# A change to a kernel

A Trainium2 kernel in Tile. Each change is traced through the code before it is run; then its result is given, and at the end why.

## The inputs

From the reference program:

~~~python
kernel_name = 'mk_metaformer_d4_conv_nhwc128_228c95'
~~~

The reference program's inputs, by name, type and shape:

~~~text
x: float32 [4, 64, 128, 128]
L0_conv_k_spec: float32 [1, 8, 16, 9, 2]
L0_conv_k_sw: float32 [1, 8]
L0_conv_k_sb: float32 [8]
L0_conv_q_spec: float32 [1, 8, 16, 9, 2]
L0_conv_q_sw: float32 [1, 8]
L0_conv_q_sb: float32 [8]
L0_conv_v_spec: float32 [1, 8, 16, 9, 2]
L0_conv_v_sw: float32 [1, 8]
L0_conv_v_sb: float32 [8]
L0_conv_p_spec: float32 [8, 1, 32, 17, 2]
L0_conv_p_sw: float32 [8, 1]
L0_conv_p_sb: float32 [1]
L0_conv_m1_spec: float32 [1, 1, 32, 17, 2]
L0_conv_m1_sw: float32 [1, 1]
L0_conv_m1_sb: float32 [1]
L0_conv_m2_spec: float32 [1, 1, 32, 17, 2]
L0_conv_m2_sw: float32 [1, 1]
L0_conv_m2_sb: float32 [1]
L0_conv_n1_g: float32 [1]
L0_conv_n1_b: float32 [1]
L0_conv_an_g: float32 [1]
L0_conv_an_b: float32 [1]
L0_conv_n2_g: float32 [1]
L0_conv_n2_b: float32 [1]
L0_conv_mo_g: float32 [1]
L0_conv_mo_b: float32 [1]
L0_ffn_W: float32 [128, 128]
L0_ffn_V: float32 [128, 128]
L0_ffn_gamma: float32 [128]
L0_ffn_beta: float32 [128]
L1_conv_enc_w: float32 [256, 128]
L1_conv_enc_b: float32 [256]
L1_conv_dec_w: float32 [128, 256]
L1_conv_dec_b: float32 [128]
L1_ffn_router_w: float32 [128, 8]
L1_ffn_router_b: float32 [8]
L1_ffn_expert_w: float32 [8, 128, 128]
L1_ffn_expert_b: float32 [8, 128]
L2_conv_ln_g: float32 [64]
L2_conv_ln_b: float32 [64]
L2_conv_in_proj_w: float32 [256, 64]
L2_conv_conv_w: float32 [128, 1, 4]
L2_conv_conv_b: float32 [128]
L2_conv_x_proj_w: float32 [36, 128]
L2_conv_dt_proj_w: float32 [128, 4]
L2_conv_dt_proj_b: float32 [128]
L2_conv_A_log: float32 [128, 16]
L2_conv_D: float32 [128]
L2_conv_out_proj_w: float32 [64, 128]
L2_conv_fc1_w: float32 [512, 128]
L2_conv_fc1_b: float32 [512]
L2_conv_fc2_w: float32 [128, 512]
L2_conv_fc2_b: float32 [128]
L2_ffn_W: float32 [128, 128]
L2_ffn_V: float32 [128, 128]
L2_ffn_gamma: float32 [128]
L2_ffn_beta: float32 [128]
L3_conv_gcn_weight: float32 [1024, 1024]
L3_conv_gcn_bias: float32 [1024]
L3_conv_gcn_q_w: float32 [256, 1024]
L3_conv_gcn_q_b: float32 [256]
L3_conv_gcn_k_w: float32 [256, 1024]
L3_conv_gcn_k_b: float32 [256]
L3_conv_gcn_v_w: float32 [1024, 1024]
L3_conv_gcn_v_b: float32 [1024]
L3_conv_q_w: float32 [256, 1024]
L3_conv_q_b: float32 [256]
L3_conv_k_w: float32 [256, 1024]
L3_conv_k_b: float32 [256]
L3_conv_v_w: float32 [1024, 1024]
L3_conv_v_b: float32 [1024]
L3_ffn_gate_w: float32 [64, 128]
L3_ffn_gate_b: float32 [64]
L3_ffn_weight1: float32 [64, 129, 512]
L3_ffn_weight2: float32 [64, 513, 128]
~~~

## The kernel

This version passes the check below. Parts that the changes do not touch are left out, as marked.

~~~python
import math
from contextlib import ExitStack
import numpy as np
import concourse.bass as bass
import concourse.tile as tile
from concourse import mybir
from concourse.masks import make_identity
F32 = mybir.dt.float32
I32 = mybir.dt.int32
# ... lines 10 to 15 stand in the diff
PSUM = bass.MemoryType.PSUM
DRAM = bass.MemoryType.DRAM
P = 128
B, H, W, C = 4, 64, 128, 128
NI = B * H
class Env:
    def __init__(self, ctx, tc):
        self.tc, self.nc = tc, tc.nc
        nc = self.nc
        pool = ctx.enter_context(tc.tile_pool(name="env", bufs=1))
        self.cells = pool
        self.scratch = ctx.enter_context(tc.tile_pool(name="scratch", bufs=4))
        self.ident = pool.tile([P, P], F32, name="ident")
        make_identity(nc, self.ident)
        self.mean_w = pool.tile([P, P], F32, name="mean_w")
        nc.vector.memset(self.mean_w, 1.0 / P)
        self.eps5 = pool.tile([P, 1], F32, name="eps5")
        nc.vector.memset(self.eps5, 1e-5)
        self.eps6 = pool.tile([P, 1], F32, name="eps6")
        nc.vector.memset(self.eps6, 1e-6)
def rsqrt(env, out, var, eps):
    nc = env.nc
    p, n = out.shape
    v = env.scratch.tile([P, 32], F32, name="rsqrt_v")[0:p, 0:n]
    t = env.scratch.tile([P, 32], F32, name="rsqrt_t")[0:p, 0:n]
    nc.vector.tensor_scalar(v, var, eps[0:p], None, ALU.add)
    nc.scalar.activation(out, v, AF.Sqrt)
    nc.vector.reciprocal(out, out)
# ... lines 44 to 47 left out
def row_stats(env, pool, x, n, tag):
    nc = env.nc
    st = pool.tile([P, n, 6], F32, name=tag + "_st")
    mv = pool.tile([P, n, 2], F32, name=tag + "_mv")
    for j in range(n):
        nc.vector.bn_stats(st[:, j, :], x[:, j, :])
        nc.vector.bn_aggr(mv[:, j, :], st[:, j, :])
    return mv
def layer_norm(env, pool, y, x, n, eps, tag):
    nc = env.nc
    mv = row_stats(env, pool, x, n, tag)
    rs = pool.tile([P, n], F32, name=tag + "_rs")
    rsqrt(env, rs, mv[:, :, 1], eps)
    for j in range(n):
        nc.vector.tensor_scalar(
            y[:, j, :], x[:, j, :], mv[:, j, 0:1], rs[:, j : j + 1], ALU.subtract, ALU.mult
        )
    return mv, rs
def image_stats(env, pool, psum, mv, n, tag):
    nc = env.nc
    mu = pool.tile([P, n], F32, name=tag + "_mu")
    var = pool.tile([P, n], F32, name=tag + "_var")
    d = pool.tile([P, n], F32, name=tag + "_d")
    ps = psum.tile([P, n], F32, name="stat")
    nc.tensor.matmul(ps, env.mean_w, mv[:, :, 0], start=True, stop=True)
    nc.vector.tensor_copy(mu, ps)
    nc.vector.tensor_sub(d, mv[:, :, 0], mu)
    nc.vector.tensor_mul(d, d, d)
    nc.vector.tensor_add(d, d, mv[:, :, 1])
    ps2 = psum.tile([P, n], F32, name="stat")
    nc.tensor.matmul(ps2, env.mean_w, d, start=True, stop=True)
    nc.vector.tensor_copy(var, ps2)
    return mu, var
def l0_constants():
# ... lines 82 to 85 left out
    th = 2 * np.pi * np.outer(n, kx) / 128
    fx = np.concatenate([np.cos(th), -np.sin(th)], 1) / 128
    k64 = np.arange(-32, 32)
    e = np.einsum("hk,wk->wh", np.exp(2j * np.pi * np.outer(np.arange(64), k64) / 64),
# ... lines 90 to 125 left out
def inverse_dft(nc, sb, psum, l1, l2, n, ex, ey, use):
    for t0 in range(0, n, 4):
        pz = psum.tile([34, 4, W], F32, name="pz")
# ... lines 129 to 133 left out
        pi = psum.tile([P, 4, C], F32, name="pi")
# ... lines 135 to 137 left out
def l0_conv(env, x, out, tscr, prm, cst):
    nc, tc = env.nc, env.tc
    KCH = ((0, 11), (11, 22), (22, 32))
    with ExitStack() as ctx:
        cp = ctx.enter_context(tc.tile_pool(name="l0cst", bufs=1))
# ... lines 143 to 166 left out
        low = [cp.tile([32, P, 34], F32, name="l1_%d" % g) for g in range(2)]
        mix = [cp.tile([P, P], F32, name="at2_%d" % g) for g in range(2)]
        with tc.tile_pool(name="l0modes", bufs=1) as mp:
# ... lines 170 to 181 left out
            with tc.tile_pool(name="l0w", bufs=1) as wp:
# ... lines 183 to 210 left out
                t0 = wp.tile([P, 1], F32, name="t0")
                nc.vector.tensor_copy(dc, sc["p_sb"])
                for h in range(8):
# ... lines 214 to 218 left out
                    pr, pi = p[:, :, :, 0], p[:, :, :, 1]
# ... lines 220 to 237 left out
            for g in range(2):
                i0 = g * P
                with ExitStack() as gctx:
# ... lines 241 to 245 left out
                    with tc.tile_pool(name="l0a", bufs=1) as ap, tc.tile_pool(name="l0b", bufs=2) as bp, tc.tile_pool(
# ... lines 247 to 252 left out
                            xt = bp.tile([P, NB, C], F32, name="xt")
# ... lines 254 to 271 left out
                                p1 = psum.tile([P, 192], F32, name="p1")
# ... lines 273 to 276 left out
                                p2 = psum.tile([64, 8, 64], F32, name="p2")
# ... lines 278 to 292 left out
                    with tc.tile_pool(name="l0a", bufs=1) as ap, tc.tile_pool(name="l0b", bufs=2) as bp, tc.tile_pool(
# ... lines 294 to 318 left out
                                pt = psum.tile([96, 3, P], F32, name="p1")
# ... lines 320 to 324 left out
                            psc = psum.tile([P, P], F32, name="p2")
# ... lines 326 to 350 left out
                            pt = psum.tile([P, P], F32, name="p1")
# ... lines 352 to 374 left out
                            pt = psum.tile([32, 4, P], F32, name="p1")
# ... lines 376 to 378 left out
                        pt = psum.tile([P, P], F32, name="p1")
# ... lines 380 to 382 left out
                        pt = psum.tile([P, P], F32, name="p1")
                        nc.tensor.transpose(pt, ah, env.ident)
                        nc.vector.scalar_tensor_tensor(at2, pt, acol, env.ident, ALU.mult, ALU.add)
        for g in range(2):
            i0 = g * P
            with tc.tile_pool(name="l0y", bufs=1) as yp:
                y = yp.tile([P, P, C], F32, name="y")
                with tc.tile_pool(name="l0t", bufs=1) as tp, tc.tile_pool(name="l0tp", bufs=3, space=PSUM) as psum:
# ... lines 391 to 394 left out
                        pm = psum.tile([P, 4, P], F32, name="pm")
# ... lines 396 to 400 left out
def l0_mixer(env, x, out, i0, y, l1, fx, fy, ex, ey, mw, sc):
    nc, tc = env.nc, env.tc
    NB = 16
    with tc.tile_pool(name="l0m", bufs=2) as sb, tc.tile_pool(name="l0s", bufs=2) as sm, tc.tile_pool(
# ... lines 405 to 409 left out
                p1 = psum.tile([P, 8, 64], F32, name="p1", bufs=1)
# ... lines 411 to 415 left out
                p2 = psum.tile([32, 8, 34], F32, name="p2", bufs=1)
# ... lines 417 to 449 left out
            xt = sb.tile([P, NB, C], F32, name="xt")
# ... lines 451 to 506 left out
def rnn_ffn(env, x, out, w, vt, gamma, beta):
    nc, tc = env.nc, env.tc
    T = H * W
    L, NCH = RNN_L, T // RNN_L
    with tc.tile_pool(name="rc", bufs=1) as cp, tc.tile_pool(name="rw", bufs=3) as sb:
        xn = cp.tile([P, B, T], F32, name="xn")
# ... lines 513 to 517 left out
        bt = cp.tile([P, 1], F32, name="bt")
# ... lines 519 to 521 left out
        st = cp.tile([P, NI // 4, 6], F32, name="st")
        bias = cp.tile([P, 1], F32, name="bias")
        start = cp.tile([P, B, NCH], F32, name="start")
        nc.vector.memset(start, 0.0)
        steps = xn.rearrange("p b (k l) -> p b k l", l=L)
        def inputs(psum, stats):
            for i in range(0, NI, 4):
                xt = sb.tile([P, 4, C], F32, name="xt")
                nc.sync.dma_start(xt, x[i : i + 4].rearrange("t w c -> w t c"))
                ln = sb.tile([P, 4, C], F32, name="ln")
# ... lines 532 to 542 left out
        def step(zp, t, prev, put):
            for b in range(0, B, 2):
                z = zp.tile([P, 2, NCH], F32, name="z")
                nc.tensor.matmul(z, wt, steps[:, b : b + 2, :, t], start=True, stop=prev is None)
                if prev is not None:
                    nc.tensor.matmul(z, vt_sb, prev(b), start=False, stop=True)
                put(z, b)
# ... lines 550 to 557 left out
        with tc.tile_pool(name="rp", bufs=2, space=PSUM) as psum:
# ... lines 559 to 562 left out
            mv = cp.tile([P, 2], F32, name="mv")
# ... lines 564 to 574 left out
        with tc.tile_pool(name="rz", bufs=4, space=PSUM) as zp:
# ... lines 576 to 578 left out
                def put(z, b):
                    if t < L - 1:
                        sigmoid(new[:, b : b + 2, :], z)
                    else:
                        sigmoid(start[:, b : b + 2, 1:NCH], z[:, :, 0 : NCH - 1])
# ... lines 584 to 605 left out
        xv = x.rearrange("(b h) w c -> h w b c", b=B)
        ov = out.rearrange("(b h) w c -> h w b c", b=B)
        with tc.tile_pool(name="rt", bufs=3, space=PSUM) as tp:
            for h in range(H):
                xt = sb.tile([P, B, C], F32, name="xt")
# ... lines 611 to 641 left out
def l1_sort(env, dscr, pk):
    nc, tc = env.nc, env.tc
    n = W * W
    with tc.tile_pool(name="sk", bufs=1) as kp, tc.tile_pool(name="st", bufs=3) as sb:
        for g in range(2):
            key = kp.tile([P, n], F32, name="key")
# ... lines 648 to 692 left out
NSORT = 8192
ROW0 = [n * (2 * W - 1 - n) // 2 for n in range(W)]
SEG, TIES = 256, 64
# ... lines 696 to 718 left out
def l1_ranks(env, dscr, pk, masks, tables):
# ... lines 720 to 723 left out
    with ExitStack() as ctx:
        kp = ctx.enter_context(tc.tile_pool(name="sk", bufs=1))
        mp = ctx.enter_context(tc.tile_pool(name="sm", bufs=3))
        sb = ctx.enter_context(tc.tile_pool(name="sb", bufs=2))
        psum = ctx.enter_context(tc.tile_pool(name="sp", bufs=1, space=PSUM))
# ... lines 729 to 742 left out
        first = kp.tile([P, 2], F32, name="first")
# ... lines 744 to 805 left out
            at = sb.tile([P, NSORT // SEG, 8], U32, name="at")
# ... lines 807 to 821 left out
            cp = sb.tile([P, NSORT // SEG, 8], I32, name="cp")
# ... lines 823 to 894 left out
        tiles = [[keys[0], keys[1]], [keys[2], keys[1]]]
# ... lines 896 to 908 left out
        pm = psum.tile([1, P], F32, name="pm")
# ... lines 910 to 921 left out
    yt = sb.tile([P, n, P], F32, name=tag + "T")
# ... lines 923 to 928 left out
def l1_distances(env, x, dscr):
    nc, tc = env.nc, env.tc
    with tc.tile_pool(name="dc", bufs=1) as cp, tc.tile_pool(name="ds", bufs=3) as sb, tc.tile_pool(
        name="dp", bufs=2, space=PSUM
    ) as psum:
# ... lines 934 to 936 left out
        for i in range(0, NI, 4):
            xt = sb.tile([P, 4, C], F32, name="xt")
            nc.sync.dma_start(xt, x[i : i + 4].rearrange("t w c -> w t c"))
            _, xT = normed_transposed(env, sb, psum, xt, 4, env.eps6, "xl")
# ... lines 941 to 947 left out
            pr = psum.tile([P, 4, P], F32, name="pr")
# ... lines 949 to 954 left out
def l1_layer(env, x, out, dscr, pk, masks, cv, ff, tables):
# ... lines 956 to 958 left out
    NB, E = 8, 8
    with tc.tile_pool(name="ec", bufs=1) as cp, tc.tile_pool(name="es", bufs=2) as sb, tc.tile_pool(
        name="ep", bufs=1, space=PSUM
    ) as psum, tc.tile_pool(name="ep2", bufs=2, space=PSUM) as ps2:
# ... lines 963 to 970 left out
        pm = psum.tile([P, C], F32, name="pl")
# ... lines 972 to 977 left out
        pm = psum.tile([P, C], F32, name="pl")
# ... lines 979 to 996 left out
        for i in range(0, NI, NB):
            xt = sb.tile([P, NB, C], F32, name="xt")
# ... lines 999 to 1001 left out
            half = rt.rearrange("p t m -> p (t m)").bitcast(I16).rearrange("p (t m s) -> p t m s", t=NB, s=2)
            above = sb.tile([P, NB, W], F32, name="above")
# ... lines 1004 to 1006 left out
            _, xT = normed_transposed(env, sb, ps2, xt, NB, env.eps6, "xl")
            nc.vector.tensor_add(xt, xt, cst.unsqueeze(1).to_broadcast([P, NB, C]))
            for j0 in range(0, NB, 4):
                pt = ps2.tile([P, 4, P], F32, name="pt")
                for j in range(4):
                    nc.tensor.matmul(pt[:, j, :], env.ident, below_t[:, j0 + j, :], start=True, stop=False)
                    nc.tensor.matmul(pt[:, j, :], above[:, j0 + j, :], env.ident, start=False, stop=True)
                wT = sb.tile([P, 4, P], F32, name="wT")
                nc.scalar.activation(wT, pt, AF.Ln, scale=1.0 / (W * W))
# ... lines 1016 to 1019 left out
                nc.vector.reciprocal(ws, pw)
# ... lines 1021 to 1024 left out
                nc.scalar.copy(v, pv)
                po = ps2.tile([P, 4, C], F32, name="pv")
                for j in range(4):
                    nc.tensor.matmul(po[:, j, :], wT[:, j, :], v[:, j, :], start=True, stop=True)
                for j in range(4):
                    xj = xt[:, j0 + j, :]
                    nc.vector.scalar_tensor_tensor(xj, po[:, j, :], ws[:, j : j + 1], xj, ALU.mult, ALU.add)
            _, xT = normed_transposed(env, sb, ps2, xt, NB, env.eps5, "xl")
# ... lines 1033 to 1036 left out
            nc.vector.tensor_add(e, pl, rb.unsqueeze(1).to_broadcast([P, NB, E]))
            mx = sb.tile([P, NB], F32, name="mx")
            nc.vector.tensor_reduce(mx, e, AX.X, ALU.max)
            nc.vector.tensor_sub(e, e, mx.unsqueeze(2).to_broadcast([P, NB, E]))
            nc.scalar.activation(e, e, AF.Exp)
            sm = sb.tile([P, NB], F32, name="sm")
            nc.vector.tensor_reduce(sm, e, AX.X, ALU.add)
            nc.vector.reciprocal(sm, sm)
            nc.vector.tensor_mul(e, e, sm.unsqueeze(2).to_broadcast([P, NB, E]))
            ei = e.unsqueeze(3).to_broadcast([P, NB, E, E])
            ej = e.unsqueeze(2).to_broadcast([P, NB, E, E])
# ... lines 1048 to 1051 left out
            nc.vector.tensor_mul(eq, eq, below.unsqueeze(1).to_broadcast([P, NB, E, E]))
# ... lines 1053 to 1056 left out
            nc.vector.scalar_tensor_tensor(g, rk, 1.5, e, ALU.is_lt, ALU.mult)
            nc.vector.tensor_reduce(sm, g, AX.X, ALU.add)
            nc.vector.reciprocal(sm, sm)
            nc.vector.tensor_mul(g, g, sm.unsqueeze(2).to_broadcast([P, NB, E]))
            for j0 in range(0, NB, 4):
                pg = psum.tile([E, 4, P], F32, name="pl")
                for j in range(4):
                    nc.tensor.transpose(pg[:, j, :], g[:, j0 + j, :], env.ident)
                gT = sb.tile([E, 4, P], F32, name="gT")
                nc.scalar.copy(gT, pg)
                pb = psum.tile([P, 4, C], F32, name="pb")
                for j in range(4):
                    nc.tensor.matmul(pb[:, j, :], gT[:, j, :], eb8, start=True, stop=True)
                nc.vector.tensor_add(xt[:, j0 : j0 + 4, :], xt[:, j0 : j0 + 4, :], pb)
                for j in range(j0, j0 + 4):
                    xj = xt[:, j, :]
                    for k in range(0, E, 4):
                        pe = ps2.tile([P, 4, C], F32, name="pv")
                        nc.tensor.matmul(pe, xT[:, j, :], ew[:, k : k + 4, :], start=True, stop=True)
                        for q in range(4):
                            nc.vector.scalar_tensor_tensor(
                                xj, pe[:, q, :], g[:, j, k + q : k + q + 1], xj, ALU.mult, ALU.add
                            )
            nc.gpsimd.dma_start(out[i : i + NB].rearrange("t w c -> w t c"), xt)
# ... lines 1081 to 1093 stand in the diff
            nc.sync.dma_start(t, src)
            return t
        half = cp.tile([P, P], F32, name="half")
        nc.vector.memset(half, 0.0)
        for b in range(2):
            nc.vector.memset(half[b * H : b * H + H, b * H : b * H + H], 1.0 / H)
        win = cp.tile([P, 2 * D], F32, name="win")
        lg = cp.tile([P, 1], F32, name="lg")
        lb = cp.tile([P, 1], F32, name="lb")
        for b in range(2):
            s = slice(b * H, b * H + H)
# ... lines 1105 to 1121 stand in the diff
        nc.scalar.activation(am, am, AF.Exp)
        nc.vector.tensor_scalar(am, am, -1.0, None, ALU.mult)
        dd = load("dd", [P, 1], prm["D"].unsqueeze(1))
        wo = load("wo", [P, H], prm["out_proj_wT"])
        f1 = load("f1", [P, F, P], prm["fc1_wT"].rearrange("c (k f) -> c k f", k=F))
# ... lines 1127 to 1248 stand in the diff
    nc.vector.tensor_reduce(m, e, AX.X, ALU.max)
    nc.vector.tensor_scalar(e, e, m, None, ALU.subtract)
    nc.scalar.activation(e, e, AF.Exp)
    nc.vector.tensor_reduce(m, e, AX.X, ALU.add)
    nc.vector.reciprocal(m, m)
    nc.vector.tensor_scalar(e, e, m, None, ALU.mult)
def l3_conv(env, x, out, prm):
    nc, tc = env.nc, env.tc
    PIX, G, KT, O = 1024, 32, 8, 2
    TOP = 2 * G // 3
    with ExitStack() as ctx:
        cp = ctx.enter_context(tc.tile_pool(name="gc", bufs=1))
        xl = [cp.tile([P, W, C], F32, name="xl%d" % g) for g in range(2)]
        gb = [cp.tile([P, P], F32, name="gb%d" % g) for g in range(2)]
        with ExitStack() as mctx:
            mp = mctx.enter_context(tc.tile_pool(name="gm", bufs=1))
            sb = mctx.enter_context(tc.tile_pool(name="gs", bufs=2))
            psum = mctx.enter_context(tc.tile_pool(name="gp", bufs=2, space=PSUM))
            poolT = mp.tile([P, KT, 2 * P], F32, name="poolT")
            for g in range(2):
                pooled = mp.tile([P, PIX], F32, name="pooled")
                for w0 in range(0, W, 4):
                    xw = xl[g][:, w0 : w0 + 4, :]
                    nc.sync.dma_start(xw, x[g * P : g * P + P, w0 : w0 + 4, :])
                    layer_norm(env, sb, xw, xw, 4, env.eps6, "ln")
                    nc.vector.tensor_reduce(
                        pooled[:, w0 * 8 : w0 * 8 + 32], xw.rearrange("p a (q b) -> p q a b", b=4), AX.XY, ALU.add
                    )
                nc.vector.tensor_scalar(pooled, pooled, 1.0 / 16, None, ALU.mult)
                for k in range(0, KT, 4):
                    pt = psum.tile([P, 4, P], F32, name="pa")
                    for j in range(4):
                        nc.tensor.transpose(pt[:, j, :], pooled[:, (k + j) * P : (k + j + 1) * P], env.ident)
                    nc.scalar.copy(poolT[:, k : k + 4, g * P : g * P + P], pt)
            preT = mp.tile([P, KT, P], F32, name="preT")
# ... lines 1284 to 1286 left out
            def column(name, n):
                t = mp.tile([P, n], F32, name=name)
                nc.sync.dma_start(t, prm[name].rearrange("(k p) -> p k", p=P))
                return t
            def weights(name, o0):
                wt = sb.tile([P, KT, O * P], F32, name="w256")
                nc.sync.dma_start(wt, prm[name].rearrange("(k p) o -> p k o", p=P)[:, :, o0 : o0 + O * P])
                return wt
            def project(name, src, n):
                wt = weights(name + "_wT", 0)
                bias = column(name + "_b", O)
                dst = mp.tile([P, O, n], F32, name=name)
                for o in range(O):
                    ps = psum.tile([P, n], F32, name="pa")
                    for k in range(KT):
                        nc.tensor.matmul(
                            ps, wt[:, k, o * P : o * P + P], src[:, k, :], start=(k == 0), stop=(k == KT - 1)
                        )
                    nc.scalar.activation(dst[:, o, :], ps, AF.Identity, bias=bias[:, o : o + 1])
                return dst
            row = mp.tile([P, PIX], F32, name="row")
            q = project("gcn_q", preT, P)
            k_ = project("gcn_k", preT, P)
            pa = psum.tile([P, P], F32, name="pa")
            for o in range(O):
                nc.tensor.matmul(pa, k_[:, o, :], q[:, o, :], start=(o == 0), stop=(o == O - 1))
            adj = mp.tile([P, G], F32, name="adj")
            for b in range(B):
                s = slice(b * G, b * G + G)
                nc.vector.tensor_copy(adj[s], pa[s, s])
            softmax_rows(env, mp, adj, G, "adj_m")
            below = mp.tile([P, PIX], F32, name="pooled").rearrange("p (i j) -> p i j", i=G)
# ... lines 1319 to 1321 left out
            ai = adj.unsqueeze(2).to_broadcast([P, G, G])
# ... lines 1323 to 1344 left out
            pa = psum.tile([P, P], F32, name="pa")
# ... lines 1346 to 1348 left out
            bias = column("gcn_v_b", KT)
            vT = mp.tile([P, KT, P], F32, name="vT")
            for p in range(KT):
                if p % O == 0:
                    wt = weights("gcn_v_wT", p * P)
                ps = psum.tile([P, P], F32, name="pa")
# ... lines 1355 to 1359 left out
            def wide(src, wname):
                for h in range(0, PIX, O * P):
                    wt = weights(wname, h)
                    ps = psum.tile([P, O * P], F32, name="pw")
# ... lines 1364 to 1369 left out
            bias = column("gcn_bias", KT)
            posT = mp.tile([P, KT, P], F32, name="vT")
            for k in range(KT):
                ps = psum.tile([P, P], F32, name="pa")
# ... lines 1374 to 1376 left out
            key = project("k", poolT, 2 * P)
# ... lines 1378 to 1383 left out
            for g in range(2):
                pa = psum.tile([P, P], F32, name="pa")
# ... lines 1386 to 1398 left out
                pa = psum.tile([P, P], F32, name="pa")
# ... lines 1400 to 1402 left out
                for h in range(2):
                    ps = psum.tile([P, 512], F32, name="pw")
# ... lines 1405 to 1410 left out
                pa = psum.tile([P, P], F32, name="pa")
# ... lines 1412 to 1415 left out
        with tc.tile_pool(name="go", bufs=3) as sb, tc.tile_pool(name="gop", bufs=4, space=PSUM) as psum:
            for g in range(2):
                for w0 in range(0, W, 8):
                    xt = sb.tile([P, 8, C], F32, name="xt")
                    nc.sync.dma_start(xt, x[g * P : g * P + P, w0 : w0 + 8, :])
                    for w in range(0, 8, 4):
                        ps = psum.tile([P, 4, C], F32, name="ps")
# ... lines 1423 to 1425 left out
def l3_ffn(env, x, out, prm):
    nc, tc = env.nc, env.tc
    E, K, T, KH = 64, 8, H * W, 4
    rows = x.rearrange("t w c -> (t w) c")
    with ExitStack() as ctx:
        cp = ctx.enter_context(tc.tile_pool(name="xc", bufs=1))
        sb = ctx.enter_context(tc.tile_pool(name="xs", bufs=2))
# ... lines 1433 to 1438 left out
        b1 = cp.tile([P, E, KH], F32, name="b1")
        b2 = cp.tile([P, C], F32, name="b2")
        for b in range(2):
            nc.sync.dma_start(b2[b * E : b * E + E], prm["weight2"][:, KH * P, :])
        with tc.tile_pool(name="xp", bufs=2, space=PSUM) as psum, tc.tile_pool(name="xq", bufs=1) as qp:
# ... lines 1444 to 1446 left out
                pt = psum.tile([P, E], F32, name="ps")
                nc.tensor.transpose(pt, b1r[:, k, :], env.ident[0:E, 0:E])
                nc.vector.tensor_copy(b1[:, :, k], pt)
            for g in range(2):
                lg = prob[g]
                for b in range(2):
                    for h in range(0, H, 4):
                        i = (2 * g + b) * H + h
                        xt = sb.tile([P, 4, C], F32, name="xt")
                        nc.sync.dma_start(xt, x[i : i + 4].rearrange("t w c -> w t c"))
                        _, xT = normed_transposed(env, sb, psum, xt, 4, env.eps5, "xl")
                        ps = psum.tile([E, 4 * P], F32, name="ps")
# ... lines 1459 to 1473 left out
                rest = qp.tile([P, T], F32, name="rest")
                nc.vector.match_replace(rest, top, lg, -1.0)
                nc.vector.scalar_tensor_tensor(lg, rest, 0.0, lg, ALU.is_lt, ALU.mult)
                at = sb.tile([P, K], I32, name="at")
# ... lines 1478 to 1481 left out
                xg = sb.tile([P, K, C], F32, name="xg")
# ... lines 1483 to 1492 left out
                pt = psum.tile([P, P], F32, name="ps")
# ... lines 1494 to 1496 left out
        NE = 4
        with tc.tile_pool(name="xw", bufs=3) as wp, tc.tile_pool(name="xwp", bufs=2, space=PSUM) as psum:
            for e0 in range(0, E, NE):
                w1 = wp.tile([P, NE, KH * P], F32, name="w1")
# ... lines 1501 to 1517 left out
                po = psum.tile([P, NE, B], F32, name="po")
# ... lines 1519 to 1524 left out
        with tc.tile_pool(name="xo", bufs=3) as op, tc.tile_pool(name="xop", bufs=3, space=PSUM) as psum:
# ... lines 1526 to 1537 left out
                            ps = psum.tile([P, 4, C], F32, name="ps")
# ... lines 1539 to 1545 left out
def metaformer(tc, a, out, cst):
    with ExitStack() as ctx:
        env = Env(ctx, tc)
        nc = tc.nc
        dp = ctx.enter_context(tc.tile_pool(name="dram", bufs=1, space=DRAM))
        state = [dp.tile([NI, W, C], F32, name="state%d" % i) for i in range(6)]
# ... lines 1552 to 1563 left out
        f0, f2 = part("L0_ffn_"), part("L2_ffn_")
# ... lines 1565 to 1596 left out
~~~

## The check

Each version is built for the chip and then run in the instruction-level simulator with its race detector on. The run must end, and the outputs must be finite and agree with the reference within bounds. A version can fail by a data race, a semaphore race, a deadlock, NaN or inf, wrong values, a read of memory that it has not written, or a refusal by the build. The simulator fills memory that was never written with NaN and refuses most reads of bytes that still belong to an earlier tile. Tile gives a tile its slot at its first write; tiles of one tag take their slots in the order in which the code first writes them, while other ready work may be reordered; a deadlock over slots is found when the kernel is built.

## Change 1, to the kernel above

~~~diff
--- before.py
+++ after.py
@@ -10,6 +10,7 @@
 U32 = mybir.dt.uint32
 I16 = mybir.dt.int16
 U8 = mybir.dt.uint8
+BF16 = mybir.dt.bfloat16
 AF = mybir.ActivationFunctionType
 ALU = mybir.AluOpType
 AX = mybir.AxisListType
@@ -1081,13 +1082,16 @@
 def l2_conv(env, x, out, prm):
     nc, tc = env.nc, env.tc
     D, S, R, F = 128, 16, 4, 4
-    NW = 4
+    NW, N = 4, 2 * S
     L = NW * C
+    HG = 4
+    LAG = 4
+    T = 2 * S
     with ExitStack() as ctx:
         cp = ctx.enter_context(tc.tile_pool(name="mc", bufs=1))
         sb = ctx.enter_context(tc.tile_pool(name="ms", bufs=2))
-        psum = ctx.enter_context(tc.tile_pool(name="mp", bufs=2, space=PSUM))
-        pbc = ctx.enter_context(tc.tile_pool(name="mb", bufs=3, space=PSUM))
+        pa = ctx.enter_context(tc.tile_pool(name="mp", bufs=2, space=PSUM))
+        pB = ctx.enter_context(tc.tile_pool(name="mb", bufs=2, space=PSUM))
         p1 = ctx.enter_context(tc.tile_pool(name="m1", bufs=1, space=PSUM))
         def load(name, shape, src):
             t = cp.tile(shape, F32, name=name)
@@ -1105,17 +1109,35 @@
             nc.sync.dma_start(win[s], prm["in_proj_wT"])
             nc.sync.dma_start(lg[s], prm["ln_g"].unsqueeze(1))
             nc.sync.dma_start(lb[s], prm["ln_b"].unsqueeze(1))
-        pb = psum.tile([P, 2], F32, name="pa")
+        pb = pa.tile([P, 2], F32, name="pa")
         for k in range(2):
             nc.tensor.matmul(pb[:, k : k + 1], win[0:H, k * D : k * D + D], lb[0:H], start=True, stop=True)
         bin_ = cp.tile([P, 2], F32, name="bin")
         nc.vector.tensor_copy(bin_, pb)
-        nc.vector.tensor_scalar(win, win, lg, None, ALU.mult)
+        nc.vector.tensor_scalar(win, win, lg, -1.0, ALU.mult, ALU.mult)
         cw = load("cw", [P, 4], prm["conv_w"].rearrange("d o k -> d (o k)"))
         cb = load("cb", [P, 1], prm["conv_b"].unsqueeze(1))
-        xp = load("xp", [P, R + 2 * S], prm["x_proj_wT"])
-        xr = cp.tile([P, 2 * S, P], F32, name="xr")
-        nc.vector.tensor_copy(xr, xp[:, R:].unsqueeze(2).to_broadcast([P, 2 * S, P]))
+        cwb = cp.tile([P, 4, P], F32, name="cwb")
+        nc.vector.tensor_copy(cwb, cw.unsqueeze(2).to_broadcast([P, 4, P]))
+        wconv = cp.tile([P, 4, D], F32, name="wconv")
+        for k in range(4):
+            pc = pa.tile([P, D], F32, name="pa")
+            nc.tensor.matmul(pc, cwb[:, k, :], env.ident, start=True, stop=True)
+            nc.vector.tensor_mul(wconv[:, k, :], win[:, 0:D], pc)
+        csum = cp.tile([P, 4], F32, name="csum")
+        nc.vector.tensor_copy(csum[:, 0:1], cw[:, 0:1])
+        for k in range(1, 4):
+            nc.vector.tensor_add(csum[:, k : k + 1], csum[:, k - 1 : k], cw[:, k : k + 1])
+        nc.vector.tensor_scalar(csum, csum, bin_[:, 0:1], None, ALU.mult)
+        nc.vector.tensor_add(cb, cb, csum[:, 3:4])
+        xp = cp.tile([P, 3 * N + R], F32, name="xp")
+        for k in range(3):
+            nc.sync.dma_start(xp[:, k * N : k * N + N], prm["x_proj_wT"][:, R:])
+        nc.sync.dma_start(xp[:, 3 * N :], prm["x_proj_wT"][:, 0:R])
+        pick = cp.tile([3 * N, N, P], BF16, name="pick")
+        for k in range(3):
+            q = slice(k * N, k * N + N)
+            nc.vector.tensor_copy(pick[q], env.ident[q, q].unsqueeze(2).to_broadcast([N, N, P]))
         dtw = load("dtw", [R, D], prm["dt_proj_wT"])
         dtb = load("dtb", [P, 1], prm["dt_proj_b"].unsqueeze(1))
         am = load("am", [P, S], prm["A_log"])
@@ -1127,122 +1149,294 @@
         b1 = load("b1", [P, F], prm["fc1_b"].rearrange("(k f) -> f k", k=F))
         f2 = load("f2", [P, F, C], prm["fc2_wT"].rearrange("(k f) c -> f k c", k=F))
         b2 = load("b2", [P, C], prm["fc2_b"].partition_broadcast(P))
+        minus1 = cp.tile([P, 1], F32, name="minus1")
+        nc.vector.memset(minus1, -1.0)
         state = [cp.tile([P, S], F32, name="state%d" % b) for b in range(2)]
-        for g in range(2):
+        chunks = [(g, w0) for g in range(2) for w0 in range(0, W, NW)]
+        boxes = [{} for _ in chunks]
+        turns = {}
+        def at(turn, *steps):
+            turns.setdefault(turn, []).extend(steps)
+        def base_table():
+            nc.scalar.preload_act_table_set("natural_log_exp_and_others")
+        def tile_of(box, key, shape, name=None, bufs=2, dt=F32, pool=None):
+            box[key] = (pool or sb).tile(shape, dt, name=name or key, bufs=bufs)
+            return box[key]
+        def norm(n, t0):
+            g, w0 = chunks[n]
+            x_ = boxes[n]
             xg = x[g * P : g * P + P]
-            last = [None, None]
-            for w0 in range(0, W, NW):
-                xt = sb.tile([P, NW, C], F32, name="xt")
-                nc.sync.dma_start(xt, xg[:, w0 : w0 + NW, :])
-                xc = sb.tile([P, NW, C], F32, name="xc")
-                layer_norm(env, sb, xc, xt, NW, env.eps6, "ln")
-                xn = xc.rearrange("p w c -> p (w c)")
-                pm = psum.tile([P, L], F32, name="pa")
-                nc.tensor.matmul(pm, half, xn, start=True, stop=True)
-                nc.vector.tensor_sub(xn, xn, pm)
-                sq = sb.tile([P, L], F32, name="sq")
-                nc.scalar.activation(sq, xn, AF.Square)
-                pm = psum.tile([P, L], F32, name="pa")
-                nc.tensor.matmul(pm, half, sq, start=True, stop=True)
-                v = sb.tile([P, L], F32, name="v")
-                nc.vector.tensor_scalar(v, pm, env.eps5, None, ALU.add)
-                nc.scalar.activation(sq, v, AF.Sqrt)
-                nc.vector.reciprocal(sq, sq)
-                t = sb.tile([P, L], F32, name="t")
-                nc.vector.tensor_mul(t, sq, sq)
-                nc.vector.tensor_mul(t, t, v)
-                nc.vector.tensor_scalar(t, t, -0.5, 1.5, ALU.mult, ALU.add)
-                nc.vector.tensor_mul(xn, xn, sq)
-                nc.vector.tensor_mul(xn, xn, t)
+            def start():
+                nc.sync.dma_start(tile_of(x_, "xt", [P, NW, C]), xg[:, w0 : w0 + NW, :])
+                tile_of(x_, "st", [P, NW, 6])
+                tile_of(x_, "mv", [P, NW, 2])
+            def stats(js):
+                for j in js:
+                    nc.vector.bn_stats(x_["st"][:, j, :], x_["xt"][:, j, :])
+                    nc.vector.bn_aggr(x_["mv"][:, j, :], x_["st"][:, j, :])
+            def var():
+                nc.vector.tensor_scalar(tile_of(x_, "v4", [P, NW]), x_["mv"][:, :, 1], env.eps6, None, ALU.add)
+            def root():
+                rs = tile_of(x_, "rs4", [P, NW])
+                nc.scalar.activation(rs, x_["v4"], AF.Ln)
+                nc.scalar.activation(rs, rs, AF.Exp, scale=-0.5)
+            def scale(js):
+                rs = x_["rs4"]
+                if 0 in js:
+                    t4, v4 = tile_of(x_, "t4", [P, NW]), x_["v4"]
+                    nc.vector.scalar_tensor_tensor(t4, rs, -0.5, rs, ALU.mult, ALU.mult)
+                    nc.vector.tensor_mul(t4, t4, v4)
+                    nc.vector.scalar_tensor_tensor(rs, t4, 1.5, rs, ALU.add, ALU.mult)
+                    tile_of(x_, "xn", [P, 3 + L], bufs=3)
+                for j in js:
+                    nc.vector.tensor_scalar(
+                        x_["xn"][:, 3 + j * C : 3 + j * C + C], x_["xt"][:, j, :], x_["mv"][:, j, 0:1],
+                        rs[:, j : j + 1], ALU.subtract, ALU.mult,
+                    )
+            def mean():
+                nc.tensor.matmul(tile_of(x_, "pm", [P, L], "pn", 1, pool=p1), half, x_["xn"][:, 3:], start=True, stop=True)
+            def centre():
+                nc.vector.tensor_sub(x_["xn"][:, 3:], x_["xn"][:, 3:], x_["pm"])
+            def square():
+                nc.scalar.activation(tile_of(x_, "sq", [P, L], bufs=1), x_["xn"][:, 3:], AF.Square)
+            def mean2():
+                nc.tensor.matmul(tile_of(x_, "pm", [P, L], "pn", 1, pool=p1), half, x_["sq"], start=True, stop=True)
+            def log():
+                nc.scalar.activation(tile_of(x_, "v", [P, L], bufs=1), x_["pm"], AF.Identity, bias=env.eps5)
+                nc.scalar.activation(tile_of(x_, "rs", [P, L], bufs=1), x_["v"], AF.Ln)
+            def exp():
+                nc.scalar.activation(x_["rs"], x_["rs"], AF.Exp, scale=-0.5)
+                nc.scalar.activation(tile_of(x_, "r2", [P, L], bufs=1), x_["rs"], AF.Square, scale=math.sqrt(0.5))
+            def newton1():
+                nc.gpsimd.tensor_tensor(x_["r2"], x_["r2"], x_["v"], ALU.mult)
+            def newton2():
+                nc.vector.scalar_tensor_tensor(x_["rs"], x_["r2"], -1.5, x_["rs"], ALU.add, ALU.mult)
+            def done():
+                xn = x_["xn"]
+                if w0 == 0:
+                    nc.gpsimd.memset(xn[:, 0:3], 0.0)
+                else:
+                    nc.gpsimd.tensor_copy(xn[:, 0:3], boxes[n - 1]["xn"][:, L : L + 3])
+                nc.gpsimd.tensor_tensor(xn[:, 3:], xn[:, 3:], x_["rs"], ALU.mult)
+            at(t0, start)
+            at(t0 + 14, lambda: stats((0, 1)))
+            at(t0 + 15, lambda: stats((2, 3)), var)
+            at(t0 + 17, root)
+            at(t0 + 18, lambda: scale((0, 1)))
+            at(t0 + 19, lambda: scale((2, 3)))
+            at(t0 + 20, mean)
+            at(t0 + 21, centre)
+            at(t0 + 22, square)
+            at(t0 + 23, mean2)
+            at(t0 + 24, log)
+            at(t0 + 25, exp)
+            at(t0 + 26, newton1)
+            at(t0 + 28, newton2)
+            at(t0 + 29, done)
+        def project(n, t0):
+            g, w0 = chunks[n]
+            x_ = boxes[n]
+            def load_res():
+                xg = x[g * P : g * P + P]
+                for b in range(2):
+                    res = tile_of(x_, "res%d" % b, [P, NW // 2, C], bufs=3)
+                    xv = xg[b * H : b * H + H].rearrange("h (q s) c -> s h q c", s=2)
+                    for s in range(2):
+                        nc.sync.dma_start(res[s * H : s * H + H], xv[s, :, w0 // 2 : w0 // 2 + NW // 2, :])
+            def conv(b):
+                hs = slice(b * H, b * H + H)
+                pc = tile_of(x_, "pc%d" % b, [P, L], "pa", pool=pa)
+                for k in range(4):
+                    nc.tensor.matmul(pc, wconv[hs, k, :], x_["xn"][hs, k : k + L], start=(k == 0), stop=(k == 3))
+                if w0 == 0:
+                    for t in range(3):
+                        nc.vector.tensor_sub(pc[:, t : t + 1], pc[:, t : t + 1], csum[:, 2 - t : 3 - t])
+            def silu():
+                for b in range(2):
+                    nc.scalar.activation(tile_of(x_, "xs%d" % b, [P, L], bufs=3), x_["pc%d" % b], AF.Silu, bias=cb)
                 for b in range(2):
                     hs = slice(b * H, b * H + H)
-                    xv = xg[hs].rearrange("h (q s) c -> s h q c", s=2)
-                    ov = out[g * P + b * H : g * P + b * H + H].rearrange("h (q s) c -> s h q c", s=2)
-                    qs = slice(w0 // 2, w0 // 2 + NW // 2)
-                    res = sb.tile([P, NW // 2, C], F32, name="res")
-                    for s in range(2):
-                        nc.sync.dma_start(res[s * H : s * H + H], xv[s, :, qs, :])
-                    xi = sb.tile([P, 3 + L], F32, name="xi%d" % b)
-                    if w0 == 0:
-                        nc.vector.memset(xi[:, 0:3], 0.0)
-                    else:
-                        nc.vector.tensor_copy(xi[:, 0:3], last[b][:, L : L + 3])
-                    last[b] = xi
-                    pi = psum.tile([P, L], F32, name="pa")
-                    nc.tensor.matmul(pi, win[hs, 0:D], xn[hs], start=True, stop=True)
-                    nc.scalar.activation(xi[:, 3:], pi, AF.Identity, bias=bin_[:, 0:1])
-                    pz = psum.tile([P, L], F32, name="pa")
-                    nc.tensor.matmul(pz, win[hs, D:], xn[hs], start=True, stop=True)
-                    z = sb.tile([P, L], F32, name="z")
-                    nc.scalar.activation(z, pz, AF.Silu, bias=bin_[:, 1:2])
-                    xs = sb.tile([P, L], F32, name="xs")
-                    nc.vector.tensor_scalar(xs, xi[:, 0:L], cw[:, 0:1], None, ALU.mult)
-                    for k in range(1, 4):
-                        nc.vector.scalar_tensor_tensor(xs, xi[:, k : k + L], cw[:, k : k + 1], xs, ALU.mult, ALU.add)
-                    nc.scalar.activation(xs, xs, AF.Silu, bias=cb)
-                    pr = psum.tile([R, L], F32, name="pa")
-                    nc.tensor.matmul(pr, xp[:, 0:R], xs, start=True, stop=True)
-                    r = sb.tile([R, L], F32, name="r")
-                    nc.scalar.copy(r, pr)
-                    pu = psum.tile([P, L], F32, name="pa")
-                    nc.tensor.matmul(pu, dtw, r, start=True, stop=True)
-                    u = sb.tile([P, L], F32, name="u")
-                    nc.scalar.activation(u, pu, AF.Identity, bias=dtb)
-                    e = sb.tile([P, L], F32, name="e")
-                    nc.scalar.activation(e, u, AF.Abs)
-                    nc.scalar.activation(e, e, AF.Exp, scale=-1.0)
-                    w = sb.tile([P, L], F32, name="w")
-                    nc.vector.tensor_scalar(w, e, 1.0, None, ALU.add)
-                    lw = sb.tile([P, L], F32, name="lw")
-                    nc.scalar.activation(lw, w, AF.Ln)
-                    nc.vector.tensor_scalar(w, w, -1.0, 1e-30, ALU.add, ALU.add)
-                    nc.vector.reciprocal(w, w)
-                    nc.vector.scalar_tensor_tensor(lw, lw, 1e-30, w, ALU.add, ALU.mult)
-                    nc.vector.tensor_mul(lw, lw, e)
-                    dt = sb.tile([P, L], F32, name="dt")
-                    nc.vector.scalar_tensor_tensor(dt, u, 0.0, lw, ALU.max, ALU.add)
-                    dx = sb.tile([P, L], F32, name="dx")
-                    nc.vector.tensor_mul(dx, dt, xs)
-                    hist = sb.tile([P, S, L], F32, name="hist")
-                    py = p1.tile([P, L], F32, name="py")
-                    for s in range(S):
-                        da = sb.tile([P, L], F32, name="da", bufs=3)
-                        nc.scalar.activation(da, dt, AF.Exp, scale=am[:, s : s + 1])
-                        pB = pbc.tile([P, L], F32, name="pbc")
-                        nc.tensor.matmul(pB, xr[:, s, :], xs, start=True, stop=True)
-                        db = sb.tile([P, L], F32, name="db", bufs=3)
-                        nc.vector.tensor_mul(db, dx, pB)
-                        first = 0.0 if w0 == 0 else state[b][:, s : s + 1]
-                        nc.vector.tensor_tensor_scan(hist[:, s, :], da, db, first, ALU.mult, ALU.add)
-                        pC = pbc.tile([P, L], F32, name="pbc")
-                        nc.tensor.matmul(pC, xr[:, S + s, :], xs, start=True, stop=True)
-                        nc.vector.tensor_mul(db, hist[:, s, :], pC)
-                        nc.tensor.matmul(py, env.ident, db, start=(s == 0), stop=(s == S - 1))
-                    nc.vector.tensor_copy(state[b], hist[:, :, L - 1])
-                    y = sb.tile([P, L], F32, name="y")
-                    nc.vector.scalar_tensor_tensor(y, xs, dd, py, ALU.mult, ALU.add)
-                    nc.vector.tensor_mul(y, y, z)
-                    po = psum.tile([P, NW, H], F32, name="pa")
-                    for j in range(NW):
-                        nc.tensor.matmul(po[:, j, :], y[:, j * C : j * C + C], wo, start=True, stop=True)
-                    o = sb.tile([P, NW * H], F32, name="o")
-                    nc.scalar.copy(o, po.rearrange("c w h -> c (w h)"))
-                    pf = p1.tile([P, F, NW * H], F32, name="pf")
+                    pz = tile_of(x_, "pz%d" % b, [P, L], "pa", pool=pa)
+                    nc.tensor.matmul(pz, win[hs, D:], x_["xn"][hs, 3:], start=True, stop=True)
+                for b in range(2):
+                    nc.scalar.activation(
+                        tile_of(x_, "z%d" % b, [P, L], bufs=3), x_["pz%d" % b], AF.Silu, bias=bin_[:, 1:2]
+                    )
+                base_table()
+            def bcr(b):
+                ps = tile_of(x_, "ps%d" % b, [3 * N + R, L], "pa", pool=pa)
+                nc.tensor.matmul(ps, xp, x_["xs%d" % b], start=True, stop=True)
+                nc.scalar.copy(tile_of(x_, "bt%d" % b, [3 * N, L], dt=BF16), ps[0 : 3 * N])
+                nc.scalar.copy(tile_of(x_, "r%d" % b, [R, L], bufs=1), ps[3 * N :])
+            def rest(b):
+                nc.vector.tensor_sub(
+                    tile_of(x_, "rest%d" % b, [2 * N, L], bufs=1), x_["ps%d" % b][0 : 2 * N], x_["bt%d" % b][0 : 2 * N]
+                )
+            def middle(b):
+                nc.scalar.copy(x_["bt%d" % b][0 : 2 * N], x_["rest%d" % b])
+            def low(b):
+                bt = x_["bt%d" % b]
+                nc.gpsimd.tensor_tensor(bt[0:N], x_["rest%d" % b][0:N], bt[0:N], ALU.subtract)
+            def steps(b):
+                pu = tile_of(x_, "pu%d" % b, [P, L], "pa", pool=pa)
+                nc.tensor.matmul(pu, dtw, x_["r%d" % b], start=True, stop=True)
+            def parts(b):
+                pu = x_["pu%d" % b]
+                nc.scalar.activation(tile_of(x_, "e%d" % b, [P, L], bufs=1), pu, AF.Abs, bias=dtb)
+                nc.scalar.activation(tile_of(x_, "up%d" % b, [P, L], bufs=1), pu, AF.Relu, bias=dtb)
+            def exp(b):
+                nc.scalar.activation(x_["e%d" % b], x_["e%d" % b], AF.Exp, scale=-1.0)
+            def one_more(b):
+                w = tile_of(x_, "w%d" % b, [P, L], bufs=1)
+                nc.scalar.activation(w, x_["e%d" % b], AF.Identity, bias=1.0)
+                nc.scalar.activation(tile_of(x_, "w1%d" % b, [P, L], "w1", 1), w, AF.Identity, bias=minus1)
+            def log(b):
+                nc.scalar.activation(x_["w%d" % b], x_["w%d" % b], AF.Ln)
+            def lost(b):
+                nc.gpsimd.tensor_tensor(x_["e%d" % b], x_["e%d" % b], x_["w1%d" % b], ALU.subtract)
+            def add_lost(b):
+                nc.gpsimd.tensor_tensor(x_["up%d" % b], x_["up%d" % b], x_["e%d" % b], ALU.add)
+            def size(b):
+                nc.gpsimd.tensor_tensor(
+                    tile_of(x_, "dt%d" % b, [P, L]), x_["w%d" % b], x_["up%d" % b], ALU.add
+                )
+            def scaled(b):
+                nc.gpsimd.tensor_tensor(
+                    tile_of(x_, "dx%d" % b, [P, L]), x_["dt%d" % b], x_["xs%d" % b], ALU.mult
+                )
+            at(t0, lambda: conv(0))
+            at(t0 + 1, lambda: conv(1))
+            at(t0 + 2, silu)
+            at(t0 + 4, lambda: bcr(0))
+            at(t0 + 5, lambda: bcr(1), lambda: rest(0))
+            at(t0 + 6, lambda: middle(0), lambda: rest(1))
+            at(t0 + 7, lambda: middle(1))
+            at(t0 + 9, lambda: low(0))
+            at(t0 + 10, lambda: low(1))
+            at(t0 + 11, lambda: steps(0))
+            at(t0 + 12, lambda: parts(0), lambda: steps(1))
+            at(t0 + 13, lambda: exp(0), lambda: parts(1))
+            at(t0 + 14, lambda: one_more(0), lambda: exp(1))
+            at(t0 + 15, lambda: lost(0))
+            at(t0 + 16, lambda: one_more(1), lambda: log(0))
+            at(t0 + 17, lambda: lost(1), lambda: log(1))
+            at(t0 + 18, lambda: add_lost(0))
+            at(t0 + 19, lambda: size(0))
+            at(t0 + 20, lambda: add_lost(1), load_res)
+            at(t0 + 21, lambda: size(1))
+            at(t0 + 22, lambda: scaled(0))
+            at(t0 + 24, lambda: scaled(1))
+        def leave(n, t0):
+            g, w0 = chunks[n]
+            x_ = boxes[n]
+            def sums(b):
+                y = tile_of(x_, "y%d" % b, [P, L], bufs=1)
+                nc.vector.scalar_tensor_tensor(y, x_["xs%d" % b], dd, x_["py%d" % b], ALU.mult, ALU.add)
+            def gate(b):
+                nc.gpsimd.tensor_tensor(x_["y%d" % b], x_["y%d" % b], x_["z%d" % b], ALU.mult)
+            def project_out(b):
+                po = p1.tile([P, NW, H], F32, name="pn")
+                for j in range(NW):
+                    nc.tensor.matmul(po[:, j, :], x_["y%d" % b][:, j * C : j * C + C], wo, start=True, stop=True)
+                nc.scalar.copy(tile_of(x_, "o%d" % b, [P, NW * H], bufs=1), po.rearrange("c w h -> c (w h)"))
+            def bias(b):
+                res = x_["res%d" % b]
+                nc.gpsimd.tensor_tensor(res, res, b2.unsqueeze(1).to_broadcast([P, NW // 2, C]), ALU.add)
+            def layer1(b):
+                for k0 in range(0, F, 2):
+                    pf = tile_of(x_, "pf%d%d" % (b, k0), [P, 2, NW * H], "pa", pool=pa)
+                    for k in range(2):
+                        nc.tensor.matmul(pf[:, k, :], f1[:, k0 + k, :], x_["o%d" % b], start=True, stop=True)
+            def gelu(b):
+                gl = tile_of(x_, "gl%d" % b, [P, F, NW * H], bufs=1)
+                for k in range(F):
+                    nc.scalar.activation(
+                        gl[:, k, :], x_["pf%d%d" % (b, k // 2 * 2)][:, k % 2, :], AF.Gelu, bias=b1[:, k : k + 1]
+                    )
+            def layer2(b):
+                p2 = tile_of(x_, "p2%d" % b, [P, NW // 2, C], "pn", 1, pool=p1)
+                for q in range(NW // 2):
                     for k in range(F):
-                        nc.tensor.matmul(pf[:, k, :], f1[:, k, :], o, start=True, stop=True)
-                    gl = sb.tile([P, F, NW * H], F32, name="gl")
-                    for k in range(F):
-                        nc.scalar.activation(gl[:, k, :], pf[:, k, :], AF.Gelu, bias=b1[:, k : k + 1])
-                    p2 = psum.tile([P, NW // 2, C], F32, name="pa")
-                    for q in range(NW // 2):
-                        for k in range(F):
-                            nc.tensor.matmul(
-                                p2[:, q, :], gl[:, k, q * P : q * P + P], f2[:, k, :], start=(k == 0), stop=(k == F - 1)
-                            )
-                    nc.vector.tensor_add(res, res, b2.unsqueeze(1).to_broadcast([P, NW // 2, C]))
-                    nc.vector.tensor_add(res, res, p2)
-                    for s in range(2):
-                        nc.gpsimd.dma_start(ov[s, :, qs, :], res[s * H : s * H + H])
+                        nc.tensor.matmul(
+                            p2[:, q, :], x_["gl%d" % b][:, k, q * P : q * P + P], f2[:, k, :],
+                            start=(k == 0), stop=(k == F - 1),
+                        )
+            def put(b):
+                res = x_["res%d" % b]
+                nc.vector.tensor_add(res, res, x_["p2%d" % b])
+                ov = out[g * P + b * H : g * P + b * H + H].rearrange("h (q s) c -> s h q c", s=2)
+                for s in range(2):
+                    nc.sync.dma_start(ov[s, :, w0 // 2 : w0 // 2 + NW // 2, :], res[s * H : s * H + H])
+            at(t0 - S + LAG, lambda: sums(0))
+            at(t0 - S + LAG + 3, lambda: gate(0))
+            at(t0 + LAG, lambda: sums(1))
+            at(t0 + LAG + 1, lambda: gate(1))
+            at(t0 + 6, lambda: project_out(0))
+            at(t0 + 7, lambda: project_out(1), lambda: bias(0))
+            at(t0 + 8, lambda: layer1(0), lambda: bias(1))
+            at(t0 + 9, lambda: gelu(0), lambda: layer1(1), lambda: gelu(1), base_table)
+            at(t0 + 11, lambda: layer2(0))
+            at(t0 + 12, lambda: put(0), lambda: layer2(1))
+            at(t0 + 13, lambda: put(1))
+        def unit(t):
+            n, b, s = t // T, t % T // S, t % S
+            return boxes[n], b, s, chunks[n][1] == 0
+        units = len(chunks) * T
+        live = {}
+        def decay(t):
+            x_, b, s, _ = unit(t)
+            da = sb.tile([P, L], F32, name="da", bufs=5)
+            nc.scalar.activation(da, x_["dt%d" % b], AF.Exp, scale=am[:, s : s + 1])
+            live["da", t] = da
+        def spread(t):
+            x_, b, s, _ = unit(t)
+            bs = pB.tile([P, L], F32, name="bs")
+            nc.tensor.matmul(bs, pick[:, s, :], x_["bt%d" % b], start=True, stop=True)
+            cs = p1.tile([P, L], F32, name="cs")
+            nc.tensor.matmul(cs, pick[:, S + s, :], x_["bt%d" % b], start=True, stop=True)
+            cc = sb.tile([P, L], F32, name="cc", bufs=4)
+            nc.scalar.copy(cc, cs)
+            live["bs", t], live["cc", t] = bs, cc
+        def one_state(t):
+            x_, b, s, first = unit(t)
+            db = p1.tile([P, L], F32, name="db")
+            nc.vector.tensor_mul(db, x_["dx%d" % b], live.pop(("bs", t)))
+            if s % HG == 0:
+                live["hist"] = sb.tile([P, HG, L], F32, name="hist", bufs=3)
+            hist = live["hist"]
+            h = hist[:, s % HG, :]
+            nc.vector.tensor_tensor_scan(
+                h, live.pop(("da", t)), db, 0.0 if first else state[b][:, s : s + 1], ALU.mult, ALU.add
+            )
+            gs = sb.tile([P, L], F32, name="gs", bufs=6)
+            nc.gpsimd.tensor_tensor(gs, h, live.pop(("cc", t)), ALU.mult)
+            if s % HG == HG - 1:
+                nc.gpsimd.tensor_copy(state[b][:, s - HG + 1 : s + 1], hist[:, :, L - 1])
+            live["gs", t] = gs
+        def summed(t):
+            x_, b, s, _ = unit(t)
+            if s == 0:
+                tile_of(x_, "py%d" % b, [P, L], "py", 1, pool=p1)
+            nc.tensor.matmul(x_["py%d" % b], env.ident, live.pop(("gs", t)), start=(s == 0), stop=(s == S - 1))
+        nc.scalar.activation(minus1, minus1, AF.Copy)
+        E_ = mybir.EngineType
+        with tc.manual_schedule(engines={E_.PE, E_.Activation, E_.DVE, E_.Pool}):
+            base_table()
+            for n in range(len(chunks)):
+                norm(n, T * (n - 2))
+                project(n, T * (n - 1))
+                leave(n, T * (n + 1))
+            for t in range(-2 * T, units + T):
+                if 0 <= t + 3 < units:
+                    decay(t + 3)
+                if 0 <= t + 1 < units:
+                    spread(t + 1)
+                if 0 <= t < units:
+                    one_state(t)
+                for step in turns.pop(t, ()):
+                    step()
+                if 0 <= t - LAG < units:
+                    summed(t - LAG)
 def softmax_rows(env, sb, e, n, name):
     nc = env.nc
     m = sb.tile([P, 1], F32, name=name)
~~~

### Trace

**Step 1. The hunks in order.**
- The header adds `BF16`.
- The constants become `N = 32`, `HG = 4`, `LAG = 4`, `T = 32`. The PSUM pools become `pa` (2), `pB` (2) and `p1` (1).
- The setup scales `win` by `lg` and by -1. It adds `cwb`, `wconv`, `csum`, a wider `xp` [128,100], and `pick` [96,32,128] in bf16. `cb` takes `csum[:, 3:4]`.
- `minus1` is added. The loop becomes tables of steps by turn: `norm`, `project`, `leave`.
- The per-state work becomes `decay`, `spread`, `one_state` and `summed`. All of it runs under `tc.manual_schedule` for PE, Activation, DVE and Pool. Output DMAs move to `nc.sync`.

**Step 2. PSUM banks.** `pa` holds one tag, 2 banks. `pB` holds `bs`, 2 banks. `p1` holds `pn`, `cs`, `db` and `py`, one each. The total is 8 of 8. The widest tiles are 512 fp32, exactly one bank; `[P, 2, NW * H]` is 2*256 = 512. Env opens no PSUM pool.

**Step 3. SBUF.** Large `sb` tags in bytes per partition:
- xt 4096, xn 6240, sq/v/rs/r2 8192, res 6144
- xs 12288, z 12288, bt 4096, r 4096, rest 4096
- e/up/w 12288, w1 2048, dt 8192, dx 8192
- y 4096, o 2048, gl 8192
- da 10240, cc 8192, hist 24576, gs 12288, small tiles about 450

The sum is about 162,300. `cp` adds about 20,100 (pick is 8192) and env about 2,200. That is about 185,000 against about 212,800, so it fits with room.

**Step 4. Does the sign survive?** `r2` is 0.5·rs², times v on Pool. `newton2` gives (r2 - 1.5)·rs, the negative of the Newton step. So xn is negated, and `win` was multiplied by -1.0. `bin_` came from `pb` before that scaling and stays positive. `pz` and `wconv` both read the negated `win`. The signs cancel everywhere.

**Step 5. The folded convolution.** `pc[m,n]` = sum over p of cwb[p,m]·ident[p,n] = cw[n,k], so `wconv[m,k,n]` = win[m,n]·cw[n,k]. Tap k reads `xn[hs, k : k + L]`, and data begins at column 3, as `xi` did. The full bias is bin·(sum of cw), which is `csum[:,3]` in `cb`. At w0 = 0, column 0 misses taps 0, 1, 2 and subtracts csum[2]. Column 1 subtracts csum[1] and column 2 subtracts csum[0]. All match the zeroed `xi[:, 0:3]`. The carry `boxes[n - 1]["xn"][:, L : L + 3]` is the last three data columns, already final.

**Step 6. Does bf16 lose digits of B and C?** `ps` rows 0-95 hold three copies of the 32 rows. `bt` rounds all of them. `rest` = ps - bt on rows 0-63. `middle` puts bf16(rest) in 0-63. `low` puts rest - middle in 0-31. Rows 64-95 are therefore high, 32-63 middle, 0-31 low. `pick[:, s, :]` has ones at s, 32+s and 64+s, so the fp32 sum restores the value to near 24 bits. Both operands are bf16. Rows 96-99 give `r`, from a legal quadrant start.

**Step 7. Softplus.** e = exp(-|u|), w = 1+e rounded, w1 = w-1. dt = ln w + relu(u) + (e - w1). The lost term should be divided by w, but it is at most half an ulp of w, near 1e-7. At e = 1e-9, ln w = 0 and the lost part is e, which is right. `lost(0)` at +15 releases `w1` before `one_more(1)` at +16. `log(0)` follows the read of w on the same engine queue, ordered by Tile.

**Step 8. Can fixed order deadlock on `pa`?** Within a period the order is:
- pc0 (+0), pc1 (+1), then at +2 both Silu reads, pz0, pz1 and their reads
- ps0 (+4), ps1 (+5), with last reads `rest(0)` at +5 and `rest(1)` at +6
- the two pf tiles (+8), `gelu(0)`, two more pf tiles, `gelu(1)` at +9
- pu0 (+11); at +12 `parts(0)` then pu1; `parts(1)` at +13

Each allocation's displaced tile has its last reader earlier in program order. At one turn, leave(m) is appended before project(m+1) and norm(m+2), and no pair collides.

**Step 9. `pn`, one bank.** po0 at +6 and po1 at +7 are each copied at once. p20 at +11 is read by `put(0)` at +12 before `layer2(1)`; p21 is read at +13. Mean is at +20, read at +21; mean2 at +23, read at +24. These are disjoint.

**Step 10. `py`, one bank.** For chunk 0, `summed` writes py0 at turns 4 to 19. `sums(0)` is at 32-16+4 = 20, and steps run before `summed(16)`, which opens py1. py1 is last written at turn 35. `sums(1)` is at 36, before `summed(32)` opens the next py0. The boundary is exact and correct.

**Step 11. Unit rings.** At turn t, da holds t..t+3 (4 of 5). bs holds t and t+1 (2 of 2). cs is copied inside `spread`. cc has 4, and t+1 displaces t-3, already used. gs holds t-4..t (5 of 6). hist displaces the group 12 units earlier, whose Pool readers were issued.

**Step 12. Chunk rings.** xs and z (3) are born at T(n-1)+2 and last read at T(n+1)+4 or +5; n+3 comes at T(n+2)+2. bt (2) is last read at Tn+30, and n+2 comes at T(n+1)+4. dt0 is ready at T(n-1)+19, and `decay` first reads at T(n-1)+29. dx1 is ready at +24, before unit Tn+16. y0 lives from 20 to turn 38, and its successor comes at 52. res is loaded at T(n-1)+20 and stored by T(n+1)+13 within 3 slots.

**Step 13. Ends of the loop.** norm(0) starts at turn -64, the first of the range. project(0) starts at -32. The last leave has t0 = 2048 and ends at 2061, inside units + T = 2080. `summed(2047)` runs at turn 2051, before `sums(1)` at 2052. No step is dropped.

**Step 14. Operand rules.** Pool operands (r2, v, xn, rs, rest, bt, e, w1, up, w, dt, dx, xs, y, z, h, cc, gs, state, res, b2) are all SBUF. DVE takes one PSUM input each time: `bs` into the PSUM `db`, then `db` in the scan. The fp32 write to `db` is legal under the Trainium skill's PSUM page. SBUF input pairs start in the same quadrant.

**Step 15. Tables and state.** Exp, Ln, Square, Identity, Copy, Abs and Relu follow `base_table()`; Silu and Gelu precede it. That Abs and Relu sit in that set is supported by the note that cheap functions are in every set. The builder's behaviour for the preload call is not printed. `state[b]` columns are read by four scans and then overwritten by Pool, with the next read 32 units later.

**Step 16. Weighing.** No fault was found. The riskiest access is the single-bank `py` handed from b = 0 to b = 1 at turn 20; running `step()` before `summed(t - LAG)` closes it. What remains is the builder's treatment of the manual schedule and the table preload. The forecast is a pass.

Verdict before the run: it passes the check (chance of passing: 80 in 100).

### Result

The version deadlocked.

~~~text
DeadlockException: Deadlock detected!
Tile xt_59306 (needed by I-59307, InstDMACopy from kernel.py::1170) is waiting for a slot of tag 'xt' (without tag= or offset=, a tile's tag is its name) of pool 'ms' (bufs=2); all of that tag's slots are held by xt_58554, xt_58712.
Tile res0_60423 (needed by I-60424, InstDMACopy from kernel.py::1245) is waiting for a slot of tag 'res0' (without tag= or offset=, a tile's tag is its name) of pool 'ms' (bufs=3); all of that tag's slots are held by res0_58651, res0_59095, res0_59759.
Tile res1_60426 (needed by I-60427, InstDMACopy from kernel.py::1245) is waiting for a slot of tag 'res1' (without tag= or offset=, a tile's tag is its name) of pool 'ms' (bufs=3); all of that tag's slots are held by res1_58654, res1_59098, res1_59762.
Tile w1_58630 (needed by I-58631, InstActivation from kernel.py::1292) is waiting for a slot of tag 'w1' (without tag= or offset=, a tile's tag is its name) of pool 'ms' (bufs=1); all of that tag's slots are held by w1_58628.
If the tiles on a line above must be live at the same time, raise bufs= for their tag or give some of them another tag.
  line 1787, in kernel: with tile.TileContext(nc) as tc:
~~~

## Trying a fix

Tag `w1` of pool `ms` has one slot. It is held by w1_58628 and wanted by w1_58630 for I-58631. `tile_of` names a tile by its key unless a name is given, so in `one_more(1)` the key `"w%d" % b` yields the tag `w1`. The next line explicitly names its own tile `w1`. Its write needs the slot of `w`, which that same write reads and `log(1)` and `size(1)` read later. Activation stops there. The `xt`, `res0` and `res1` lines follow: their holders' later steps stand behind this point in the fixed order. The explicit name `w1` set it off. The repair chosen is a distinct tag for w - 1; a second slot would leave unlike tiles sharing one ring. The other printed keys and names in `ms` do not clash this way.

~~~diff
--- before.py
+++ after.py
@@ -1290,5 +1290,5 @@
                 w = tile_of(x_, "w%d" % b, [P, L], bufs=1)
                 nc.scalar.activation(w, x_["e%d" % b], AF.Identity, bias=1.0)
-                nc.scalar.activation(tile_of(x_, "w1%d" % b, [P, L], "w1", 1), w, AF.Identity, bias=minus1)
+                nc.scalar.activation(tile_of(x_, "w1%d" % b, [P, L], "wless1", 1), w, AF.Identity, bias=minus1)
             def log(b):
                 nc.scalar.activation(x_["w%d" % b], x_["w%d" % b], AF.Ln)
~~~

With its own tag, w - 1 for b = 0 is read by `lost(0)` at +15 before `one_more(1)` writes the next at +16, and the `w` tiles keep `w0` and `w1`. The new slot costs 2048 bytes per partition, already counted in the trace's total of about 185,000. The `xt` and `res` rings recount as free in time. The remaining risk is a later fault in numerics or table preload that the build stop concealed. Chance of passing: 85 in 100.

The patched version passed the check.

The run confirms that giving w - 1 its own tag removes the deadlock and that no second fault which the check can find lay behind it; it was not run on a chip. The patch cures the fault for the check and adds no order. It gives up no overlap and no part of the change, and takes one more slot of 2048 bytes per partition. Renaming the `w` tiles instead would also part the two tags.

## Why change 1 failed

The deciding rule comes from the message and the helper: without `tag=` or `offset=`, a tile's tag is its name, and `tile_of` passes `name=name or key`. The box keys `w1` and `w11` differ, so the box shows no clash, while the tag is one. Before the change `w` had the literal name `w` in both passes over b, and no tile held w - 1 beside it: `w` was overwritten in place.

On a chip. The build stops while the instructions are being ordered, so no program exists and nothing reaches a chip.

The trace in hindsight. Step 7 went wrong. It noted that "`lost(0)` at +15 releases `w1` before `one_more(1)` at +16" and stopped there, treating `w1` as the tag of the subtracted tile only. It never expanded `"w%d" % b` at b = 1.

Step 3 shows the same blindness. It lists "e/up/w 12288", which already contains a 2048-byte `w1`, and then "w1 2048" again. In the failing version those are one tag with one slot, so the total was 2048 bytes too high. The patched version has both slots, so the count fits it, and the fit holds either way.

Step 12 walked the chunk rings but left out the single-slot tags `e`, `up`, `w` and `w1`. Step 16's "No fault was found" and its choice of `py` as the riskiest access therefore rested on an incomplete list.

Step 8 also misnames the chunks that meet. From their t0 on, `leave(m)` runs from T(m+1), `project(n)` from T(n-1) and `norm(n)` from T(n-2), so `leave(m)` shares its turns with `project(m+2)` and `norm(m+3)`, not with `project(m+1)` and `norm(m+2)`. The order of appending is the same, so the conclusion of step 8 stands.

To carry over. When a change builds tile names by formatting an index into a prefix, expand every name for every index and look for two that coincide, the names written out as literals included. For each shared tag, check that `bufs` covers the tiles live at once, above all where one instruction reads one and writes the other.
